# A change to a kernel

A Trainium2 kernel in raw Bass. Each change is traced through the code before it is run; then its result is given, and at the end why.

## The inputs

From the reference program:

~~~python
kernel_name = 'mk_macaron_d1_jaxref_r8_7b8864'
_drawn_inputs = setup_inputs
def setup_inputs(seed: int=0):
    np.random.seed(seed)
    _w = jnp.asarray
    def _L0_attn_setup():
        import jax, jax.numpy as jnp
        import numpy as np
        B, S, E, H, G = (2, 256, 256, 16, 4)
        D = E // H
        key = jax.random.key(seed)
        ks = jax.random.split(key, 7)
        scale = 1.0 / np.sqrt(E)
        x = jax.random.normal(ks[0], (B, S, E), dtype=jnp.float32)
        Wq = jax.random.normal(ks[1], (H, E, D), dtype=jnp.float32) * scale
        bq = jax.random.normal(ks[2], (H, D), dtype=jnp.float32) * 0.02
        Wk = jax.random.normal(ks[3], (G, E, D), dtype=jnp.float32) * scale
        bk = jax.random.normal(ks[4], (G, D), dtype=jnp.float32) * 0.02
        Wv = jax.random.normal(ks[5], (G, E, D), dtype=jnp.float32) * scale
        bv = jax.random.normal(ks[6], (G, D), dtype=jnp.float32) * 0.02
        return {'x': x, 'Wq': Wq, 'bq': bq, 'Wk': Wk, 'bk': bk, 'Wv': Wv, 'bv': bv}
    _L0_attn_in = _L0_attn_setup()
    def _L0_ffn_setup():
        import jax, jax.numpy as jnp
        import numpy as np
        H, I, E = (256, 512, 8)
        B, S = (2, 256)
        key = jax.random.key(seed)
        ks = jax.random.split(key, 5)
        scale = 0.02
        return {'hidden_states': jax.random.normal(ks[0], (B, S, H), dtype=jnp.float32), 'router_w': jax.random.normal(ks[1], (H, E), dtype=jnp.float32) * scale, 'gate_w': jax.random.normal(ks[2], (E, H, I), dtype=jnp.float32) * scale, 'up_w': jax.random.normal(ks[3], (E, H, I), dtype=jnp.float32) * scale, 'down_w': jax.random.normal(ks[4], (E, I, H), dtype=jnp.float32) * scale}
    _L0_ffn_in = _L0_ffn_setup()
    _d = {'L0_attn_x': _L0_attn_in['x'], 'L0_attn_Wq': _L0_attn_in['Wq'], 'L0_attn_bq': _L0_attn_in['bq'], 'L0_attn_Wk': _L0_attn_in['Wk'], 'L0_attn_bk': _L0_attn_in['bk'], 'L0_attn_Wv': _L0_attn_in['Wv'], 'L0_attn_bv': _L0_attn_in['bv'], 'L0_ffn_router_w': _L0_ffn_in['router_w'], 'L0_ffn_gate_w': _L0_ffn_in['gate_w'], 'L0_ffn_up_w': _L0_ffn_in['up_w'], 'L0_ffn_down_w': _L0_ffn_in['down_w']}
    _x0 = _d['L0_attn_x']
    _d['L0_attn_x'] = jax.random.normal(jax.random.fold_in(jax.random.key(seed), 1), (8, 256, 256), dtype=_x0.dtype)
    del _x0
    return _d
def setup_inputs(seed=0):
    import zlib
    import numpy as np
    out = dict(_drawn_inputs(seed))
    spreads = {}
    factors = {'L0_attn_bq': 8.0,
     'L0_attn_bk': 8.0,
     'L0_ffn_router_w': 4.376,
     'L0_ffn_gate_w': 4.08,
     'L0_ffn_up_w': 4.045,
     'L0_ffn_down_w': 4.043}
    for name, (base, spread) in spreads.items():
        noise = np.random.default_rng([zlib.crc32(name.encode()), seed]).standard_normal(out[name].shape)
        drawn = base * np.exp(spread * noise) if base else spread * noise
        out[name] = jnp.asarray(drawn.astype(out[name].dtype))
    for name, factor in factors.items():
        out[name] = (out[name] * factor).astype(out[name].dtype)
    return out
~~~

## The kernel

This version passes the check below. Parts that the changes do not touch are left out, as marked.

~~~python
from contextlib import ExitStack
import concourse.bass as bass
import numpy as np
from concourse import mybir
F32 = mybir.dt.float32
BF16 = mybir.dt.bfloat16
I32 = mybir.dt.int32
ALU = mybir.AluOpType
ACT = mybir.ActivationFunctionType
AX = mybir.AxisListType
P = 128
B, S, H = 8, 256, 256
T = B * S
NT = T // P
C = H // P
TB = S // P
NE, I = 8, 512
# ... lines 18 to 23 left out
NP = 2 * NE + 1
# ... lines 25 to 28 left out
NH, NG, D = 16, 4, 16
HG = NH // NG
# ... lines 31 to 34 left out
Q_PART = (0, 0, 0, 2, 1, 1)
K_PART = (2, 1, 0, 0, 0, 1)
KROWS = len(Q_PART) * D
EARLY = 3
WARM = 10
# ... lines 40 to 45 stand in the diff
NV = 11
XG, OB, QB, VB = NE, 4, 3, 4
FIRST_B = (5, 6)
FIRST = 5
STAGE = 8
SLOTS = 4
# ... lines 52 to 54 left out
FINAL = B - 1
NQV = 4
QW = 64
NQB = S // QW
LATE = NH // 4 * B - 7
# ... lines 60 to 62 left out
CONSTB = {"identb": P, "before": P, "ones": P, "iota": P, "toks": NT * 2, "mask": HG * P}
CONSTB_AT = dict(zip(CONSTB, np.cumsum([0] + list(CONSTB.values())[:-1]).tolist()))
CONSTB_N = sum(CONSTB.values())
# ... lines 66 to 71 stand in the diff
    return p == MIX or p >= NP
def mixed_before(p):
    return (p > MIX) + max(p - NP, 0)
def constants():
# ... lines 76 to 78 left out
    def put(a, at, name, v):
        v = np.asarray(v, np.float32).reshape(-1, np.asarray(v).shape[-1])
        a[:, at[name]:at[name] + v.shape[1]] = v
# ... lines 82 to 100 left out
    half = np.arange(QW)
    put(b, CONSTB_AT, "mask", np.tile(np.where(half[None, :] > half[:, None], NEG, 0.0), (P // QW, HG * P // QW)))
    return f, b
def macaron(nc, x, wq, bq, wkv, bk, bv, router, wall, constf, constb, onerow,
            out):
    with ExitStack() as ctx:
        def sb(name, shape, dt=F32):
            return ctx.enter_context(nc.sbuf_tensor(name, shape, dt))
        def sem(name):
            return ctx.enter_context(nc.semaphore(name))
# ... lines 111 to 122 left out
        bk_s = sb("bk_s", [NG * D, 1])
# ... lines 124 to 169 left out
        half = QB * NH * S // 2
# ... lines 171 to 183 left out
        qp = views["qp"].rearrange("p a b c -> p (a b c)").bitcast(BF16).rearrange(
            "p (r k i m q) -> p r k i m q", r=2, k=3, i=NQB, m=2)
        stage = area[:, half:half + NQ * WE].rearrange("p (q n) -> p q n", q=NQ)
        avg = area[:, 0:P]
        zeros = PTf[:, 4 * I:5 * I]
        def part(at, *shape):
# ... lines 190 to 202 left out
        k32 = sb("k32", [NG * D, S])
# ... lines 204 to 206 left out
        Qs = area[:, 0:half].bitcast(BF16).rearrange("p (r h i n) -> p r h i n", r=QB, h=NH // 2, i=NQB)
        Ks = area[:, half:full].bitcast(BF16).rearrange("p (r h s) -> p r h s", r=QB, h=NG)
        V = sb("V", [P, VB, TB, NG, 2 * D])
        mxa = sb("mxa", [P, 2, NH // 2, NQB])
        nmx = sb("nmx", [P, NH // 2, NQB], BF16)
        mT = sb("mT", [NH // 2 * NQB, P], BF16)
# ... lines 213 to 215 left out
        OT = sb("OT", [P, 2, S])
        wide = xnrT[:].rearrange("p c s -> p (c s)")[:, 0:C * SLOTS * 32].rearrange("p (c q n) -> p c q n", c=C, q=SLOTS)
# ... lines 218 to 220 left out
        at = sb("at", [P, TB, HG * D])
        bank = [ctx.enter_context(nc.psum_tensor(f"bank{i}", [P, 512], F32)) for i in range(8)]
# ... lines 223 to 225 left out
        def cstb(name):
            return cb[:, CONSTB_AT[name]:CONSTB_AT[name] + CONSTB[name]]
        ident, identb = cst("ident"), cstb("identb")
        rsf = rs[:].bitcast(F32)
        s_x = [sem(f"s_x{b}") for b in range(B)]
        s_cf = sem("s_cf")
        s_wr = sem("s_wr")
        s_cb = sem("s_cb")
# ... lines 234 to 240 stand in the diff
        s_const = sem("s_const")
        s_one = sem("s_one")
        dve = sem("dve")
        pool = sem("pool")
        s_st = [sem(f"s_st{k}") for k in range(3)]
# ... lines 246 to 251 left out
        s_ls = sem("s_ls")
# ... lines 253 to 281 left out
        a_kv = sem("a_kv")
        a_q32 = sem("a_q32")
        a_k32 = sem("a_k32")
        a_v = sem("a_v")
        a_vt = sem("a_vt")
        a_vp = sem("a_vp")
        a_qh = sem("a_qh")
# ... lines 289 to 294 stand in the diff
        a_nm = sem("a_nm")
        a_mp = sem("a_mp")
        a_ms = sem("a_ms")
        a_mq = [sem(f"a_mq{i}") for i in range(QB)]
        a_st = sem("a_st")
        a_e = sem("a_e")
# ... lines 301 to 304 left out
        a_x3 = sem("a_x3")
# ... lines 306 to 321 left out
        def ln_stats(k, i, seen):
# ... lines 323 to 331 left out
            nc.vector.tensor_scalar(rs[:, t0:t1], hv[:, t0:t1], -1.0, RSQRT_MAGIC,
                                    ALU.mult, ALU.add).then_inc(s_st[k], 1)
# ... lines 334 to 373 left out
        def ln_newton(k, i, seen, eng=nc.gpsimd):
            t0, t1 = tiles(k, i)
            v, r, n = ve[:, t0:t1], rsf[:, t0:t1], nw[:, t0:t1]
            eng.wait_ge(s_st[k], i + 1)
# ... lines 378 to 398 left out
        def round_stats_done(b, seen):
            nc.vector.wait_ge(a_x3, NG * B if b == FINAL else NG * b)
# ... lines 401 to 413 left out
        def round_guess(b, seen):
            nc.vector.wait_ge(dve, seen[0])
            nc.vector.tensor_scalar(of_round(rs[:], b), of_round(hv[:], b), -1.0, RSQRT_MAGIC,
                                    ALU.mult, ALU.add).then_inc(s_st[2], 1)
# ... lines 418 to 420 left out
        def round_newton(b, seen, *part):
            eng, steps = (nc.vector, newton_dve) if b == FINAL else (nc.gpsimd, newton)
            eng.wait_ge(s_st[2], b + 1)
# ... lines 424 to 430 left out
        def ln_apply(b, eng=nc.vector, which=range(TB)):
            done, n = (s_rs[1], 1 + (b >= 1) + (b >= 2)) if b < 5 else (s_rs[2], b - 4)
            eng.wait_ge(done, n)
            if b >= 2:
                eng.wait_ge(s_xp[1], b - 1)
                eng.wait_ge(s_xn, TB * b)
            for i in which:
                t = TB * b + i
                eng.tensor_scalar(xn[:, b % 2, i, :], xt[:, t, :], mv[:, t, 0:1], rsf[:, t:t + 1],
                                  ALU.subtract, ALU.mult).then_inc(s_xn, 1)
        def ln_transpose(k, b, ps):
            if k == 0:
                nc.tensor.wait_ge(s_x[b], 16)
            elif k == 1:
                nc.tensor.wait_ge(s_xn, TB * (b + 1))
            else:
                nc.tensor.wait_ge(a_x3, NG * (b + 1))
            src = xn[:, b % 2] if k == 1 else xt[:, TB * b:TB * b + TB]
            o = ps[:].rearrange("p (c s) -> p c s", c=C)
            for i in range(TB):
                for c in range(C):
                    last = nc.tensor.transpose(o[:, c, i * P:(i + 1) * P],
                                               src[:, i, c * P:(c + 1) * P], ident)
            last.then_inc(s_xp[k], 1)
        def ln_evacuate(k, b, ps):
            nc.scalar.wait_ge(s_xp[k], b + 1)
            dst = xnT[:, b % 2] if k < 2 else xnrT[:]
            nc.scalar.copy(dst, ps[:].rearrange("p (c s) -> p c s", c=C)).then_inc(s_xs[k], 1)
# ... lines 459 to 465 stand in the diff
        def centre_dve():
            v = nc.vector
            v.wait_ge(s_wc, 1)
# ... lines 469 to 472 left out
            v.tensor_copy(wide[:, :, 0, 0:NE], wrc[:]).then_inc(s_wc, 1)
        def spread_router(p):
            p.wait_ge(s_wc, 3)
            for q in range(1, SLOTS):
                p.tensor_copy(wide[:, :, q, NE * q:NE * q + NE], wrc[:]).then_inc(s_wc, 1)
        def round_of(b):
            return next(i for i, (b0, b1) in enumerate(LOGIT_ROUNDS) if b0 <= b < b1)
        def logits_first(b):
# ... lines 481 to 486 left out
            elif i == 0:
# ... lines 488 to 510 left out
        def logits(b, ps):
            pe = nc.tensor
            pe.wait_ge(s_xs[2], b + 1)
            for i in range(TB):
                for c in range(C):
                    last = pe.matmul(ps[:, i * NE:(i + 1) * NE], xnrT[:, c, i * P:(i + 1) * P],
                                     wrc[:, c, :], start=(c == 0), stop=(c == C - 1))
            last.then_inc(s_lp[1], 1)
        def logits_copy(b, ps):
            a = nc.scalar
            a.wait_ge(s_lp[1], b + 1)
            a.copy(lg[:, TB * b:TB * b + TB], ps[:, 0:TB * NE].rearrange("p (t e) -> p t e", e=NE)).then_inc(s_ls, 1)
        def route_scale(l, phase):
# ... lines 524 to 529 left out
            else:
                v.wait_ge(s_ls, t1 // TB)
# ... lines 532 to 540 left out
        def rows_written(eng, phase):
            if phase == 0:
                eng.wait_ge(s_rowa, 16 * BA)
            else:
                eng.wait_ge(s_rowb, 16 * (B - BA))
        def write_rows(eng, b):
            eng.wait_ge(a_x3, NG * (b + 1))
# ... lines 548 to 696 left out
        def warm(n=WARM, ps=bank[3]):
            for i in range(n):
                nc.tensor.matmul(ps[:], identb, cstb("mask"), start=True, stop=True)
        def first_ranks_pe(l, ranks, counts):
            pe = nc.tensor
            pe.wait_ge(s_oh[l], 1)
            first_counts_pe(counts)
            n = TA * NE
            o2 = oh[:].rearrange("p t e -> p (t e)")[:, 0:n]
            pe.matmul(ranks[:, 0:n], cstb("before"), o2, start=True, stop=False)
            for s in range(1, TA):
                last = pe.matmul(ranks[:, s * NE:n], cstb("ones"), o2[:, 0:n - s * NE],
                                 start=False, stop=(s == TA - 1))
            last.then_inc(s_ra[l], 1)
# ... lines 711 to 714 left out
        def first_slots_pe(l, ps):
            pe = nc.tensor
            for t in range(TA):
                if t == 0:
                    pe.wait_ge(s_ja[l], 2)
                if t == TA // 2:
                    pe.wait_ge(s_ja[l], 3)
                last = pe.matmul(ps[:, 0:NV * NE], R1[:, t, :], V1[:, t].rearrange("p k e -> p (k e)"),
                                 start=(t == 0), stop=(t == TA - 1))
            last.then_inc(s_sa[l], 1)
# ... lines 725 to 745 left out
        def tiles_over(eng, l):
            eng.wait_ge(s_us[l], 3)
# ... lines 748 to 895 left out
        def ffn_down(l, n, off):
# ... lines 897 to 904 left out
            for i in range(IC):
                at = 2 * C * I + i * H
                if n == MIX:
                    for q in range(NQ):
                        last = pe.matmul(y[SUB * q:SUB * q + SUB, :], hT[:, n % 2, i, SUB * q:SUB * q + SUB],
                                         stage[:, q, at:at + H], start=(i == 0), stop=(i == IC - 1),
                                         tile_position=(0, SUB * q))
                else:
                    last = pe.matmul(y, hT[:, n % 2, i, :],
                                     W[:, bass.ds(off + at, H)] if mixed(n) else W[:, off + at:off + at + H],
                                     start=(i == 0), stop=(i == IC - 1))
            last.then_inc(f_y[l], 1)
        def further_pe(l, j, used, off):
            pe = nc.tensor
            if j == 2 * NE + NO:
                closing_pe(l, j, off)
# ... lines 921 to 926 stand in the diff
                if mixed(j - 1):
                    ffn_transpose_hidden(l, j - 1)
# ... lines 929 to 949 stand in the diff
            for j in range(NP):
                if j == 0:
                    ffn_transpose(l, 0)
                    if l == 0:
                        warm(2, bank[2])
                    else:
                        ln_transpose(2, B - 1, bank[4])
# ... lines 957 to 964 left out
                if j + 1 < NP:
# ... lines 966 to 968 left out
                if l == 1 and j == 0:
                    logits(B - 1, bank[7])
# ... lines 971 to 977 left out
        def ffn_act(l):
            a = nc.scalar
            def copy_tile(n):
# ... lines 981 to 983 left out
                a.copy(xT[:, n % 2], bank[5][:, 0:H].rearrange("p (c s) -> p c s", c=C)).then_inc(f_xs[l], 1)
# ... lines 985 to 1103 left out
        def a_proj_q(b, ps=(bank[7], bank[7]), halves=(0, 1)):
            pe = nc.tensor
            if 0 in halves:
                pe.wait_ge(s_xs[1], b + 1)
            for m in halves:
                for c in range(C):
                    last = pe.matmul(ps[m][:, m * S:(m + 1) * S], wq_s[:, c, m * P:(m + 1) * P],
                                     xnT[:, b % 2, c, :], start=(c == 0), stop=(c == C - 1))
                last.then_inc(a_q, 1)
        def a_proj_kv(b, ps=bank[6]):
            for c in range(C):
                last = nc.tensor.matmul(ps[:, 0:S], wkv_s[:, c, :], xnT[:, b % 2, c, :],
                                        start=(c == 0), stop=(c == C - 1))
            last.then_inc(a_kv, 1)
        def a_vt_act(b, ps=bank[6]):
            a = nc.scalar
            a.wait_ge(a_kv, b + 1)
            if b >= 1:
                a.wait_ge(a_vp, b)
            a.copy(vT[NG * D:P], ps[NG * D:P, 0:S]).then_inc(a_vt, 1)
        def a_vt_pe(b, ps=bank[6]):
            nc.tensor.wait_ge(a_vt, b + 1)
            nc.tensor.wait_ge(a_k32, b + 1)
            for i in range(TB):
                last = nc.tensor.transpose(ps[:, S + i * NG * D:S + (i + 1) * NG * D],
                                           vT[NG * D:P, i * P:(i + 1) * P], ident[NG * D:P, NG * D:P])
            last.then_inc(a_vp, 1)
        def a_split_act(b, ps=(bank[7], bank[7])):
            a = nc.scalar
            if b >= 1:
                a.wait_ge(a_qr, 2 * b)
# ... lines 1135 to 1138 left out
            last.then_inc(a_q32, 1)
# ... lines 1140 to 1142 left out
        def a_high_q(b):
            a = nc.scalar
            if b >= 2:
                a.wait_ge(a_qs[(b - 2) % QB], stacks_written(b - 2))
            a.wait_ge(a_q32, b + 1)
            a.copy(qp[:, b % 2, 0], q32[:]).then_inc(a_qh, 1)
        def a_high_k(b):
            a = nc.scalar
            a.wait_ge(a_k32, b + 1)
            a.copy(kp[:, b % 2, 0], k32[:]).then_inc(a_qh, 1)
        def a_split_act3(b):
            a = nc.scalar
            a.wait_ge(a_qr, 2 * b + 1)
            a.copy(qp[:, b % 2, 1], qr[:]).then_inc(a_qm, 1)
            a.wait_ge(a_qr, 2 * b + 2)
            a.copy(kp[:, b % 2, 1], kr[:]).then_inc(a_qm, 1)
        def a_split_dve(b, ps=bank[6]):
            a_split_k(b, ps)
            a_split_v(b, ps)
        def a_split_k(b, ps=bank[6]):
            v = nc.vector
            v.wait_ge(a_kv, b + 1)
# ... lines 1165 to 1170 stand in the diff
            v.tensor_tensor(V[:, b % VB, :, :, 0:D],
                            ps[:, S:S + TB * NG * D].rearrange("p (t g d) -> p t g d", t=TB, g=NG),
                            bv_s[:].rearrange("p (g d) -> p g d", g=NG).unsqueeze(1).to_broadcast([P, TB, NG, D]),
                            ALU.add).then_inc(a_v, 1)
# ... lines 1175 to 1177 left out
        def a_rest_q(b, v=nc.vector):
            v.wait_ge(a_qh, 2 * b + 1)
            if b >= 1:
                v.wait_ge(a_ql, 2 * b)
            v.tensor_tensor(qr[:], q32[:], qp[:, b % 2, 0], ALU.subtract).then_inc(a_qr, 1)
        def a_rest_k(b, v=nc.vector):
            v.wait_ge(a_qh, 2 * b + 2)
            v.tensor_tensor(kr[:], k32[:], kp[:, b % 2, 0], ALU.subtract).then_inc(a_qr, 1)
        def a_split_dve3(b, v=nc.vector):
            v.wait_ge(a_qm, 2 * b + 1)
            v.tensor_tensor(qp[:, b % 2, 2], qr[:], qp[:, b % 2, 1], ALU.subtract).then_inc(a_ql, 1)
            v.wait_ge(a_qm, 2 * b + 2)
            v.tensor_tensor(kp[:, b % 2, 2], kr[:], kp[:, b % 2, 1], ALU.subtract).then_inc(a_ql, 1)
        def a_stack_q(eng, b, part):
            r = b % QB
            if b >= QB and part == 0:
                eng.wait_ge(a_st, 3 * NG * (b - QB + 1))
            eng.wait_ge((a_qh, a_qm, a_ql)[part], 2 * b + 1)
# ... lines 1196 to 1250 stand in the diff
            if b >= 1:
                v.wait_ge(a_mp, b)
            v.tensor_scalar(nmx[:], mxa[:, b % 2], -1.0, None, ALU.mult).then_inc(a_nm, 1)
        def a_neg_pe(b):
            pe = nc.tensor
            pe.wait_ge(a_nm, b + 1)
            pe.transpose(bankm[0:NH // 2 * NQB, 0:P], nmx[:].rearrange("p h i -> p (h i)"), identb).then_inc(a_mp, 1)
        def a_neg_copy(b):
            v = nc.vector
            v.wait_ge(a_mp, b + 1)
            if b >= 1:
                v.wait_ge(a_mq[(b - 1) % QB], 16 * ((b - 1) // QB + 1))
            v.tensor_copy(mT[:], bankm[0:NH // 2 * NQB, 0:P]).then_inc(a_ms, 1)
        def a_scores(n, u):
            pe = nc.tensor
            b, g = divmod(n, NG)
            r = b % QB
            if g == 0 and u == 0:
                pe.wait_ge(a_mq[r], 16 * (b // QB + 1))
            if n >= 1:
                pe.wait_ge(a_e, 3 * (n - 1) + u + 1)
            i0, k0 = ((0, 0), (2, 0), (2, P))[u]
            for h in range(2):
                o = bank[u][:, h * S:(h + 1) * S].rearrange("p (m i q) -> p i m q", m=2, i=2)
                last = pe.matmul(o, Ks[0:KROWS + 1, r, g, k0:k0 + P],
                                 Qs[0:KROWS + 1, r, 2 * g + h, i0:i0 + 2].rearrange("p i (m q) -> p i m q", m=2),
                                 start=True, stop=True)
            last.then_inc(a_st, 1)
        def a_exp(n, u):
# ... lines 1280 to 1283 left out
            a.activation(PT[:, n % 2, u * 512:(u + 1) * 512], bank[u][:], ACT.Exp,
                         scale=D ** -0.5).then_inc(a_e, 1)
# ... lines 1286 to 1292 left out
        def a_values(n):
            pe = nc.tensor
            b, g = divmod(n, NG)
            pe.wait_ge(a_pm, 2 * n + 2)
            pe.wait_ge(a_v, b + 1)
            if n >= 1:
                pe.wait_ge(a_os, n)
            c0 = (n % 2) * S
            early = PT[:, n % 2, 0:1024].rearrange("p (u h q) -> p h u q", u=2, h=HG)
            for h in range(HG):
                pe.matmul(bank[5][32 * h:32 * h + 32, c0:c0 + S].rearrange("p (u q) -> p u q", u=2),
                          V[:, b % VB, 0, g, :], early[:, h], start=True, stop=False, tile_position=(0, 32 * h))
            for h in range(HG):
                last = pe.matmul(bank[5][32 * h:32 * h + 32, c0 + P:c0 + S], V[:, b % VB, 1, g, :],
                                 PT[:, n % 2, 1024 + h * P:1024 + (h + 1) * P], start=False, stop=True,
                                 tile_position=(0, 32 * h))
            last.then_inc(a_o, 1)
        def a_values_copy(n):
# ... lines 1311 to 1314 left out
            a.copy(OT[:, n % 2, :], bank[5][:, (n % 2) * S:(n % 2) * S + S]).then_inc(a_os, 1)
        def heads_bank(n):
            return bank[3] if n >= LATE and n % 2 else bank[7]
        def a_heads_pe(n):
            pe = nc.tensor
            pe.wait_ge(a_os, n + 1)
            if n > LATE:
                pe.wait_ge(a_x3, n - 1)
            elif n == LATE:
                pe.wait_ge(a_am, 3 * NG * B)
            elif n >= 1:
                pe.wait_ge(a_x3, n)
            for i in range(TB):
                last = pe.transpose(heads_bank(n)[:, i * P:(i + 1) * P], OT[:, n % 2, i * P:(i + 1) * P], ident)
            last.then_inc(a_ot, 1)
# ... lines 1330 to 1338 left out
        def a_heads_add(n, seen):
            b, g = divmod(n, NG)
            nc.vector.wait_ge(dve, seen[0])
            xs = xt[:, TB * b:TB * b + TB, HG * D * g:HG * D * (g + 1)]
            nc.vector.tensor_tensor(xs, xs, at[:], ALU.add).then_inc(a_x3, 1)
        def owners(n):
# ... lines 1345 to 1347 left out
            v.tensor_scalar(own[:, n % 2, 0:P], cstb("iota"), tok, None, ALU.is_equal)
            v.tensor_scalar(own[:, n % 2, P:S], cstb("iota"), float(P), tok, ALU.add, ALU.is_equal).then_inc(s_own, 1)
        def rest_pe(n, first):
            pe = nc.tensor
            pe.wait_ge(s_own, n - (NP - 2) + 1)
            pe.wait_ge(f_o[0], n + 1)
            for i in range(TB):
                last = pe.matmul(bank[0][:, i * H:(i + 1) * H], own[:, n % 2, i * P:(i + 1) * P], ob[:, n % OB, :],
# ... lines 1356 to 1358 left out
        def rest_dve(seen):
            v = nc.vector
            v.wait_ge(s_x[0], 32)
# ... lines 1362 to 1367 stand in the diff
        @block.sync
        def _(sp):
            for b in range(B):
                sp.dma_start(xt[:, TB * b:TB * b + TB, :],
                             x[S * b:S * b + S, :].rearrange("(t p) f -> p t f", p=P)).then_inc(s_x[b], 16)
            def load_expert(e):
                n = WE // 3
                for m in range(3):
                    sp.dma_start(W[:, e * WE + m * n:e * WE + (m + 1) * n],
# ... lines 1377 to 1379 left out
            for e in range(EARLY, NE):
                sp.wait_ge(s_pace, e - EARLY + 1)
                load_expert(e)
            for dst, src in ((wq_s[:], wq.rearrange("(c p) e -> p c e", p=P)),
                             (wkv_s[:], wkv.rearrange("(c p) e -> p c e", p=P)),
                             (bq_s[:], bq), (bk_s[:], bk), (bv_s[:], bv)):
                sp.dma_start(dst, src).then_inc(s_aw, 16)
            sp.wait_ge(s_most, 1)
            sp.wait_ge(f_up[0], MIX + 1)
            for b in range(B):
                if b == 1:
                    sp.wait_ge(s_fin[0], 1)
# ... lines 1392 to 1408 stand in the diff
            a_stack_k(sp, 2, 2)
            for b in range(B):
                if b + 1 < B:
                    a_max_row(sp, b + 1)
                if b + 3 < B:
                    a_stack(sp, b + 3)
        @block.gpsimd
        def _(p):
            seen = [0]
            p.memset(wide, 0.0).then_inc(s_const, 1)
            nc.gpsimd.memset(V[:], 0.0).then_inc(s_const, 1)
            p.wait_ge(s_const, 2)
            nc.gpsimd.memset(V[:, :, :, :, D:D + 1], 1.0).then_inc(s_const, 1)
            p.wait_ge(s_const, 3)
            spread_router(p)
            zero_rows(p)
            ffn_pool(0, seen)
            ln_newton(1, 1, seen)
# ... lines 1427 to 1433 stand in the diff
            for n in range(NG * B):
                if n + 1 < NG * B:
                    a_mask(n + 1)
                b, g = divmod(n, NG)
                if g < TB and b + 4 < B:
                    ln_apply(b + 4, p, (g,))
# ... lines 1440 to 1443 left out
                if n == LATE - 2:
                    round_newton(B - 3, seen, (0, 1))
                if n == LATE - 1:
                    round_newton(B - 3, seen, (2,))
                if LATE + 2 <= n < LATE + 5:
                    round_newton(B - 2, seen, (n - LATE - 2,))
            ffn_pool(1, seen)
        @block.scalar
        def _(a):
# ... lines 1453 to 1467 left out
            ln_evacuate(1, 0, PRO_T[0])
            a_split_act(0, PRO_Q[0])
            a_high_q(0)
            a_vt_act(0, PRO_KV[0])
            a_high_k(0)
            a_split_act3(0)
            a_stack_k(a, 0, 0)
            a_stack_k(a, 0, 1)
            ln_evacuate(1, 1, PRO_T[1])
            a_split_act(1, PRO_Q[1])
            a_vt_act(1, PRO_KV[1])
            a_high_q(1)
            a_high_k(1)
            ln_evacuate(1, 2, PRO_T[2])
# ... lines 1482 to 1492 stand in the diff
            for n in range(NG * B):
                b, g = divmod(n, NG)
                more = n + 1 < NG * B
                prep = b + 3 < B
                if more:
# ... lines 1498 to 1502 left out
                if more:
# ... lines 1504 to 1509 left out
                if prep and g == 0:
                    a_split_act(b + 3)
                    a_vt_act(b + 3)
                if g == 3 and b >= 1:
                    logits_copy(b - 1, bank[6])
                if n == LATE:
# ... lines 1516 to 1518 left out
            write_rows(a, B - 1)
            ffn_act(1)
        @block.vector
# ... lines 1522 to 1528 stand in the diff
                    centre_dve()
            ln_stats(0, 0, seen)
            ln_newton(0, 0, seen, v)
# ... lines 1532 to 1554 left out
            ln_apply(0)
# ... lines 1556 to 1561 left out
            a_split_k(0, PRO_KV[0])
# ... lines 1563 to 1565 left out
            ln_apply(1)
            for t in range(t1 - TB, t1):
                ln_sums(1, t, seen)
            ln_stats(1, 2, seen)
# ... lines 1570 to 1600 stand in the diff
                    round_stats_done(b, seen)
                if g == 1 and prep:
# ... lines 1603 to 1610 stand in the diff
                    a_split_dve2(b + 3)
                if g == 1 and b + 1 < B:
# ... lines 1613 to 1620 stand in the diff
                    a_neg_dve(b + 1)
                if g == 0 and b + 5 < B:
                    round_stats_next(b, seen)
                if g == 2 and b < B - 2:
                    round_guess(b, seen)
                if n == LATE:
                    route_scale(1, 0)
                    round_stats(B - 2, seen)
                if n == LATE + 1:
                    route_choice(1, 0, seen, (0, 1))
                if n == LATE + 2:
                    route_choice(1, 0, seen, (2,))
                    first_values(1, seen)
                if n == LATE + 3:
                    first_ranks(1, seen, bank[4])
                if n == LATE + 5:
# ... lines 1637 to 1643 left out
        def _(pe):
            pe.wait_ge(s_zero, 1)
# ... lines 1646 to 1648 left out
            for b in range(B):
                if b >= 2:
                    pe.wait_ge(s_xs[0], b - 1)
                ln_transpose(0, b, bank[6 + b % 2])
                if b == 0:
                    centre_pe()
                elif b == BA + 1:
# ... lines 1656 to 1661 left out
                if b == BA + 1:
                    pe.wait_ge(s_cb, 16)
                    first_ranks_pe(0, bank[5], bank[1])
                if b == B - 1:
                    first_slots_pe(0, bank[1])
            logits_first(B - 1)
            warm(WARM_WAIT // 2, bank[2])
# ... lines 1669 to 1761 stand in the diff
    a = {k: np.asarray(v) for k, v in inputs.items()}
    cf, cbf = constants()
    import ml_dtypes
    wq = a["L0_attn_Wq"].reshape(NH // 2, 2, H, D).transpose(2, 1, 3, 0).reshape(H, -1)
    bq = a["L0_attn_bq"].reshape(NH // 2, 2, D).transpose(1, 2, 0).reshape(2, P)
    arrays = {
        "x": a["L0_attn_x"].reshape(T, H),
        "wq": np.ascontiguousarray(wq),
        "bq": np.ascontiguousarray(bq.T),
        "wkv": np.concatenate([a["L0_attn_Wk"].transpose(1, 2, 0).reshape(H, -1),
                               a["L0_attn_Wv"].transpose(1, 0, 2).reshape(H, -1)], 1),
        "bk": np.ascontiguousarray(a["L0_attn_bk"].T).reshape(NG * D, 1),
        "bv": np.ascontiguousarray(np.broadcast_to(a["L0_attn_bv"].reshape(1, -1), (P, NG * D))),
# ... lines 1775 to 1778 left out
        "onerow": np.ones((1, QB * NG * S), ml_dtypes.bfloat16),
# ... lines 1780 to 1783 left out
    out = nc.dram_tensor("out", (T, H), F32, kind="ExternalOutput").ap()
# ... lines 1785 to 1787 left out
~~~

## The check

Each version is built for the chip and then run in the instruction-level simulator with its race detector on. The run must end, and the outputs must be finite and agree with the reference within bounds. A version can fail by a data race, a semaphore race, a deadlock, NaN or inf, wrong values, a read of memory that it has not written, or a refusal by the build. The simulator fills memory that was never written with NaN and refuses most reads of bytes that still belong to an earlier tile. The race detector takes semaphore waits and drains, with what follows from them, as order. Queue order serves between TensorE's matmuls and transposes, except in the row-tile case below; on another engine it does not order a compute instruction's write after an earlier compute instruction's read, whatever the distance. It also counts as data races, when nothing orders them, two engines on one PSUM bank and 32-partition quadrant, reads included; two matmuls from different row tiles of one tiling mode into one bank and quadrant; and two Pool instructions in which different Q7 cores both read or both write the same 16 partitions, the cores being counted from each operand's start partition. A wait on an engine's compute instruction covers its earlier compute instructions. Most reads of SBUF or PSUM bytes last written under another tensor's name are refused, padding included.

## Change 1, to the kernel above

~~~diff
--- before.py
+++ after.py
@@ -40,6 +40,9 @@
 WARM_ARM = 8
 WARM_REST = 6
 DOUBLE = 5
+FIRST_HALF = 2 * NG
+AHEAD = NG + 3
+SCORES = 3 * NG + 3
 WARM_FRONT = 7
 WARM_WAIT = 12
 PHASE_TILES = ((0, TA), (TA, NT))
@@ -66,6 +69,15 @@
 def split_partitions(a, n):
     (row, p), *cols = a.ap
     return bass.AP(a.tensor, a.offset, [[row * (p // n), n], [row, p // n], [1, int(np.prod([c for _, c in cols]))]])
+def chunk(n):
+    if n < FIRST_HALF:
+        return divmod(n, 2)
+    if n < 3 * NG:
+        return n - FIRST_HALF, 2
+    return divmod(n, 3)
+def chunks(n, u):
+    at = 3 * (n + AHEAD) + u
+    return range(at, at + 1) if at < 3 * NG * B else ()
 def tile_of(p):
     return p if p < MIX or p >= NP else 2 * NE if p == MIX else p - 1
 def mixed(p):
@@ -234,7 +246,6 @@
         s_zero = sem("s_zero")
         s_lt = sem("s_lt")
         s_lc = sem("s_lc")
-        s_avg = sem("s_avg")
         s_wc = sem("s_wc")
         s_aw = sem("s_aw")
         s_w = [sem(f"s_w{e}") for e in range(NE)]
@@ -289,6 +300,7 @@
         a_qr = sem("a_qr")
         a_qm = sem("a_qm")
         a_ql = sem("a_ql")
+        a_qa = sem("a_qa")
         a_qs = [sem(f"a_qs{i}") for i in range(QB)]
         a_a = sem("a_a")
         a_am = sem("a_am")
@@ -459,7 +471,7 @@
         def centre_pe():
             pe = nc.tensor
             pe.wait_ge(s_wr, 16)
-            pe.wait_ge(s_avg, 1)
+            pe.wait_ge(s_zero, 2)
             for c in range(C):
                 last = pe.matmul(bank[5][:, 0:NE], avg, wr[:, c, :], start=(c == 0), stop=(c == C - 1))
             last.then_inc(s_wc, 1)
@@ -921,6 +933,8 @@
                 return
             with pe.If(used <= j - NP):
                 closing_pe(l, j, off)
+                if l == 0 and j == NP:
+                    attention_pe()
             with pe.Else():
                 at_j = weights_at(j - NP)
                 ffn_transpose(l, j)
@@ -929,21 +943,15 @@
                 ffn_gate_up(l, j, at_j)
                 ffn_down(l, j - 1, off)
                 further_pe(l, j + 1, used, at_j)
+                if l == 0 and j == NP:
+                    attention_pe()
         def closing_pe(l, j, off):
-            pe = nc.tensor
             if mixed(j - 1):
                 ffn_transpose_hidden(l, j - 1)
             ffn_down(l, j - 1, off)
             if l == 0:
                 rest_pe(j - 2, True)
                 rest_pe(j - 1, False)
-                warm(WARM_ARM)
-                pe.wait_ge(s_st[1], 1)
-                warm(WARM_REST)
-                pe.wait_ge(s_aw, 16 * 5)
-                ln_transpose(1, 0, PRO_T[0])
-                a_proj_q(0, PRO_Q[0])
-                a_proj_kv(0, PRO_KV[0])
         def ffn_pe(l):
             pe = nc.tensor
             offs = [(tile_of(j) % NE) * WE for j in range(NP)]
@@ -1165,6 +1173,11 @@
             if b >= 1:
                 v.wait_ge(a_qr, 2 * b)
             v.tensor_scalar(k32[:], ps[0:NG * D, 0:S], bk_s[:], None, ALU.add).then_inc(a_k32, 1)
+        def a_keys_act(b, ps):
+            a = nc.scalar
+            a.wait_ge(a_kv, b + 1)
+            a.wait_ge(a_qr, 2 * b)
+            a.activation(k32[:], ps[0:NG * D, 0:S], ACT.Identity, bias=bk_s[:]).then_inc(a_k32, 1)
         def a_split_v(b, ps=bank[6]):
             v = nc.vector
             v.wait_ge(a_vp, b + 1)
@@ -1196,55 +1209,63 @@
             third = qp[:, b % 2, part].rearrange("p i m q -> p (i m q)")
             for k in [k for k, q in enumerate(Q_PART) if q == part]:
                 eng.dma_start(Qs[k * D:k * D + D, r].rearrange("d h i n -> d (h i n)"), third).then_inc(a_qs[r], 16)
+        def a_first_q(eng, part, half):
+            i0 = NQB // 2 * (1 - half)
+            eng.wait_ge((a_qh, a_qm, a_ql)[part], 1)
+            third = qp[:, 0, part, i0:i0 + NQB // 2].rearrange("p i m q -> p (i m q)")
+            for k in [k for k, q in enumerate(Q_PART) if q == part]:
+                eng.dma_start(Qs[k * D:k * D + D, 0, :, i0:i0 + NQB // 2].rearrange("d h i n -> d h (i n)"),
+                              third).then_inc((a_qa, a_qs[0])[half], 16)
         def a_stack_k(eng, b, part):
             r = b % QB
             eng.wait_ge((a_qh, a_qm, a_ql)[part], 2 * b + 2)
             third = kp[:, b % 2, part]
             for k in [k for k, q in enumerate(K_PART) if q == part]:
-                eng.dma_start(Ks[k * D:k * D + D, r].rearrange("d g s -> d (g s)"), third).then_inc(a_qs[r], 16)
+                eng.dma_start(Ks[k * D:k * D + D, r].rearrange("d g s -> d (g s)"), third).then_inc(
+                    a_qs[r] if b else a_qa, 16)
         def a_stack(sp, b):
             for part in range(3):
                 a_stack_q(sp, b, part)
                 a_stack_k(sp, b, part)
         def stacks_written(b):
-            return 16 * (len(Q_PART) + len(K_PART)) * (b // QB + 1)
+            n = 16 * (len(Q_PART) + len(K_PART))
+            return n * (b // QB) + (16 * len(Q_PART) if b % QB == 0 else n)
         def a_max_row(sp, b):
             r = b % QB
             sp.wait_ge(a_ms, b + 1)
             sp.dma_start(Qs[KROWS:KROWS + 1, r].rearrange("o h i n -> o (h i n)"), mT[:]).then_inc(a_mq[r], 16)
-        def a_max_pe(m, u):
-            pe = nc.tensor
+        def a_max_pe(n):
+            pe = nc.tensor
+            m, u = chunk(n)
             b, g = divmod(m, NG)
             r = b % QB
-            if g == 0 and u == 0:
+            if n == 0:
+                pe.wait_ge(a_qa, 16 * (len(Q_PART) + len(K_PART)))
+            elif n == FIRST_HALF or b > 0 and g == 0 and u == 0:
                 pe.wait_ge(a_qs[r], stacks_written(b))
-            n = 3 * m + u
             if n >= 2:
                 pe.wait_ge(a_am, n - 1)
             o = bank[3 + n % 2]
-            blocks = ((3, 0, 2 * P),), ((2, 0, 2 * P), (0, 3 * QW, 2 * P)), ((1, 0, P),)
             for h in range(2):
-                for i, at, step in blocks[u]:
+                for i, at in (((3, 0),), ((2, 0),), ((1, 0), (0, 2 * QW)))[u]:
                     w = QW * (i + 1)
-                    pe.matmul(o[:, h * step + at:h * step + at + w], Qs[0:KROWS, r, 2 * g + h, i, :],
+                    pe.matmul(o[:, 2 * P * h + at:2 * P * h + at + w], Qs[0:KROWS, r, 2 * g + h, i, :],
                               Ks[0:KROWS, r, g, 0:w], start=(h == 0 and at == 0), stop=False)
-            diagonal = (slice(3 * QW, 4 * QW), slice(2 * QW, 4 * QW), slice(QW, 2 * QW))[u]
-            wide = (2 * P, 2 * P, P)[u]
-            n = diagonal.stop - diagonal.start
-            pe.matmul(o[:, 0:2 * wide].rearrange("p (h k) -> p h k", h=2)[:, :, diagonal], identb,
-                      cstb("mask")[:, 0:2 * n].rearrange("p (h k) -> p h k", h=2),
+            diagonal = (slice(3 * QW, 4 * QW), slice(2 * QW, 3 * QW), slice(QW, 3 * QW))[u]
+            w = diagonal.stop - diagonal.start
+            pe.matmul(o[:].rearrange("p (h k) -> p h k", h=2)[:, :, diagonal], identb,
+                      cstb("mask")[:, 0:2 * w].rearrange("p (h k) -> p h k", h=2),
                       start=False, stop=True).then_inc(a_a, 1)
-        def a_max_dve(m, u):
-            v = nc.vector
+        def a_max_dve(n):
+            v = nc.vector
+            m, u = chunk(n)
             b, g = divmod(m, NG)
-            n = 3 * m + u
             v.wait_ge(a_a, n + 1)
-            o = bank[3 + n % 2][:, 0:(2 * S, 2 * S, S)[u]].rearrange("p (h k) -> p h k", h=2)
+            o = bank[3 + n % 2][:].rearrange("p (h k) -> p h k", h=2)
             out = mxa[:, b % 2, 2 * g:2 * g + 2]
-            if u == 1:
-                v.tensor_reduce(out[:, :, 0], o[:, :, 3 * QW:4 * QW], AX.X, ALU.max)
-                o = o[:, :, 0:3 * QW]
-            v.tensor_reduce(out[:, :, (3, 2, 1)[u]], o, AX.X, ALU.max).then_inc(a_am, 1)
+            if u == 2:
+                v.tensor_reduce(out[:, :, 0], o[:, :, 2 * QW:3 * QW], AX.X, ALU.max)
+            v.tensor_reduce(out[:, :, 3 - u], o[:, :, 0:(4 - u) * QW], AX.X, ALU.max).then_inc(a_am, 1)
         def a_neg_dve(b):
             v = nc.vector
             v.wait_ge(a_am, 3 * NG * (b + 1))
@@ -1362,6 +1383,105 @@
             v.wait_ge(s_rest, 1)
             first = xt[:, 0:TB, :]
             link(v.tensor_tensor(first, first, bank[0][:].rearrange("p (t f) -> p t f", t=TB), ALU.add), seen)
+        def attention_pe():
+            pe = nc.tensor
+            warm(WARM_ARM)
+            pe.wait_ge(s_st[1], 1)
+            warm(WARM_REST)
+            pe.wait_ge(s_aw, 16 * 5)
+            ln_transpose(1, 0, PRO_T[0])
+            a_proj_q(0, PRO_Q[0])
+            a_proj_kv(0, PRO_KV[0])
+            warm(WARM_REST)
+            pe.wait_ge(a_qr, 2)
+            warm(WARM_REST)
+            ln_transpose(1, 1, PRO_T[1])
+            a_vt_pe(0, PRO_KV[0])
+            warm(2)
+            a_proj_q(1, PRO_Q[1])
+            a_proj_kv(1, PRO_KV[1])
+            pe.wait_ge(s_one, 16)
+            for n in range(3 * AHEAD):
+                a_max_pe(n)
+                if n == 0:
+                    a_vt_pe(1, PRO_KV[1])
+                if n == 3:
+                    ln_transpose(1, 2, PRO_T[2])
+                if n == 5:
+                    pe.wait_ge(a_q32, 1)
+                    a_proj_q(2, PRO_Q[2], (0,))
+                if n == 7:
+                    a_proj_q(2, PRO_Q[2], (1,))
+                if n == 9:
+                    pe.wait_ge(a_v, 1)
+                    pe.wait_ge(a_k32, 1)
+                    a_proj_kv(2, PRO_KV[2])
+                if 3 * NG - 2 <= n < SCORES:
+                    warm(2, bank[0])
+                if n == 3 * NG - 1:
+                    a_neg_pe(0)
+                    a_vt_pe(2, PRO_KV[2])
+                if n == 3 * NG + 1:
+                    pe.wait_ge(a_q32, 3)
+                    ln_transpose(1, 3, PRO_T[3])
+                if n == SCORES:
+                    warm(3, bank[0])
+                    pe.wait_ge(a_v, 3)
+                    for i in range(3):
+                        a_scores(0, i)
+            for n in range(NG * B):
+                b, g = divmod(n, NG)
+                if n + 1 < NG * B:
+                    a_scores(n + 1, 0)
+                for c in chunks(n, 0):
+                    a_max_pe(c)
+                if n + 1 < NG * B:
+                    a_scores(n + 1, 1)
+                if g == 1 and b + 3 < B:
+                    a_vt_pe(b + 3)
+                if g == 2 and b >= 1:
+                    pe.wait_ge(a_ms, min(b + 2, B))
+                    if b >= 2:
+                        pe.wait_ge(s_ls, b - 1)
+                    ln_transpose(2, b - 1, bank[6])
+                if g == 3 and b >= 1:
+                    logits(b - 1, bank[6])
+                for c in chunks(n, 1):
+                    a_max_pe(c)
+                if n + 1 < NG * B:
+                    a_scores(n + 1, 2)
+                if g == 1:
+                    if b >= 2:
+                        pe.wait_ge(s_ls, b - 1)
+                    pe.wait_ge(a_v, min(b + 4, B))
+                    if b + 1 < B:
+                        a_neg_pe(b + 1)
+                a_values(n)
+                for c in chunks(n, 2):
+                    a_max_pe(c)
+                if g == 0 and b + 3 < B:
+                    if n >= 2:
+                        pe.wait_ge(a_x3, n - 1)
+                    a_proj_q(b + 3)
+                    a_proj_kv(b + 3)
+                if g == 0 and b == B - 3:
+                    pe.wait_ge(s_ls, b - 1)
+                    warm(5, bank[6])
+                if n == LATE + 2:
+                    first_ranks_pe(1, bank[4], bank[4][:, P:])
+                if n == LATE + 4:
+                    first_slots_pe(1, bank[4][:, P:])
+                if n >= 1:
+                    pe.wait_ge(a_q32, min(b + 4, B))
+                    a_heads_pe(n - 1)
+                if g == 3 and b + 4 < B:
+                    pe.wait_ge(a_ms, b + 2)
+                    if b >= 1:
+                        pe.wait_ge(s_ls, b)
+                    ln_transpose(1, b + 4, bank[6])
+            a_heads_pe(NG * B - 1)
+            pe.wait_ge(s_ls, B - 1)
+            ffn_pe(1)
         PRO_T = (bank[6], bank[0], bank[6], bank[7])
         PRO_Q = ((bank[7], bank[4]), (bank[1], bank[1]), (bank[7], bank[7]))
         PRO_KV = (bank[5], bank[2], bank[5])
@@ -1392,17 +1512,21 @@
                 sp.dma_start(xt[:, TB * b:TB * b + TB, :],
                              x2d[S * b:S * b + S, :].rearrange("(t p) f -> p t f", p=P)).then_inc(s_x[b], 16)
             sp.dma_start(Ks[KROWS:KROWS + 1].rearrange("o r g s -> o (r g s)"), onerow).then_inc(s_one, 16)
-            a_stack_q(sp, 0, 0)
-            a_stack_q(sp, 0, 1)
-            a_stack_q(sp, 0, 2)
+            a_first_q(sp, 0, 0)
+            a_first_q(sp, 1, 0)
+            a_first_q(sp, 2, 0)
             a_stack_k(sp, 0, 2)
+            a_first_q(sp, 0, 1)
+            a_first_q(sp, 1, 1)
+            a_first_q(sp, 2, 1)
             a_stack_q(sp, 1, 0)
             a_stack_q(sp, 1, 1)
             a_stack_k(sp, 1, 1)
             a_stack_q(sp, 1, 2)
             a_stack_k(sp, 1, 2)
+            a_max_row(sp, 0)
             a_stack_q(sp, 2, 0)
-            a_max_row(sp, 0)
+            a_stack_k(sp, 2, 0)
             a_stack_q(sp, 2, 1)
             a_stack_k(sp, 2, 1)
             a_stack_q(sp, 2, 2)
@@ -1427,7 +1551,6 @@
             ln_newton(1, 2, seen)
             a_split_dve2(1, p)
             a_split_dve3(1, p)
-            ln_apply(3, p)
             a_split_dve2(2, p)
             a_split_dve3(2, p)
             a_mask(0)
@@ -1482,11 +1605,11 @@
             a_split_act3(1)
             a_stack_k(a, 1, 0)
             a_split_act(2, PRO_Q[2])
-            a_vt_act(2, PRO_KV[2])
+            a_keys_act(2, PRO_KV[2])
             a_high_q(2)
             a_high_k(2)
+            a_vt_act(2, PRO_KV[2])
             a_split_act3(2)
-            a_stack_k(a, 2, 0)
             ln_evacuate(1, 3, PRO_T[3])
             for u in range(3):
                 a_exp(0, u)
@@ -1522,7 +1645,7 @@
         def _(v):
             seen = [0]
             v.memset(R1[:, 0:4, :], 0.0).then_inc(s_zero, 1)
-            v.memset(avg, 1.0 / H).then_inc(s_avg, 1)
+            v.memset(avg, 1.0 / H).then_inc(s_zero, 1)
             for t in range(*tiles(0, 0)):
                 ln_sums(0, t, seen)
                 if t == 1:
@@ -1570,31 +1693,25 @@
             v.wait_ge(s_const, 3)
             a_split_v(0, PRO_KV[0])
             a_split_k(1, PRO_KV[1])
-            for m in range(NG + 3):
-                for u in range(3):
-                    a_max_dve(m, u)
-                    if (m, u) == (0, 0):
-                        ln_apply(2)
-                    if (m, u) == (0, 2):
-                        a_split_v(1, PRO_KV[1])
-                    if (m, u) == (2, 1):
-                        a_split_k(2, PRO_KV[2])
-                    if (m, u) == (3, 0):
-                        a_split_v(2, PRO_KV[2])
-                    if (m, u) == (NG - 1, 2):
-                        a_neg_dve(0)
-                        a_neg_copy(0)
+            for n in range(3 * AHEAD):
+                a_max_dve(n)
+                if n == 2:
+                    ln_apply(2)
+                if n == 3 * NG - 1:
+                    a_neg_dve(0)
+                    a_neg_copy(0)
+                    a_split_v(1, PRO_KV[1])
+                    ln_apply(3)
+                    a_split_v(2, PRO_KV[2])
             for n in range(NG * B):
                 b, g = divmod(n, NG)
-                m = n + NG + 3
-                more = m < NG * B
                 prep = b + 3 < B
                 if g == 1 and prep:
                     a_split_k(b + 3)
                 if n >= 2:
                     a_heads_sum(n - 2, seen)
-                if more:
-                    a_max_dve(m, 0)
+                for c in chunks(n, 0):
+                    a_max_dve(c)
                 if n >= 2:
                     a_heads_div(n - 2, seen)
                 if g == 2 and 1 <= b < B - 2:
@@ -1603,8 +1720,8 @@
                     a_split_v(b + 3)
                 if n >= 2:
                     a_heads_add(n - 2, seen)
-                if more:
-                    a_max_dve(m, 1)
+                for c in chunks(n, 1):
+                    a_max_dve(c)
                 if g == 2 and b < B - 2:
                     round_aggr(b, seen)
                 if g == 1 and prep:
@@ -1613,8 +1730,8 @@
                     a_neg_copy(b + 1)
                 if g == 2 and b < B - 2:
                     round_eps(b, seen)
-                if more:
-                    a_max_dve(m, 2)
+                for c in chunks(n, 2):
+                    a_max_dve(c)
                 if g == 2 and b < B - 2:
                     round_half(b, seen)
                 if g == 0 and b + 1 < B:
@@ -1669,93 +1786,6 @@
             logits_pick(2)
             warm(WARM_WAIT // 2, bank[2])
             ffn_pe(0)
-            ln_transpose(1, 1, PRO_T[1])
-            a_vt_pe(0, PRO_KV[0])
-            a_proj_q(1, PRO_Q[1])
-            a_proj_kv(1, PRO_KV[1])
-            pe.wait_ge(s_one, 16)
-            for m in range(NG + 3):
-                for u in range(3):
-                    a_max_pe(m, u)
-                    if (m, u) == (0, 1):
-                        a_vt_pe(1, PRO_KV[1])
-                    if (m, u) == (0, 2):
-                        ln_transpose(1, 2, PRO_T[2])
-                    if (m, u) == (1, 1):
-                        pe.wait_ge(a_q32, 1)
-                        a_proj_q(2, PRO_Q[2], (0,))
-                    if (m, u) == (1, 2):
-                        a_proj_q(2, PRO_Q[2], (1,))
-                    if (m, u) == (2, 0):
-                        pe.wait_ge(a_v, 1)
-                        pe.wait_ge(a_k32, 1)
-                        a_proj_kv(2, PRO_KV[2])
-                    if (m, u) == (2, 2):
-                        a_vt_pe(2, PRO_KV[2])
-                    if m == NG - 1 or m == NG or (m, u) == (NG + 1, 0):
-                        warm(1, bank[0])
-                    if (m, u) == (NG - 1, 2):
-                        a_neg_pe(0)
-                    if (m, u) == (NG, 1):
-                        pe.wait_ge(a_q32, 3)
-                        ln_transpose(1, 3, PRO_T[3])
-                    if (m, u) == (NG + 1, 0):
-                        for i in range(3):
-                            a_scores(0, i)
-            for n in range(NG * B):
-                b, g = divmod(n, NG)
-                m = n + NG + 3
-                if n + 1 < NG * B:
-                    a_scores(n + 1, 0)
-                if m < NG * B:
-                    a_max_pe(m, 0)
-                if n + 1 < NG * B:
-                    a_scores(n + 1, 1)
-                if g == 1 and b + 3 < B:
-                    a_vt_pe(b + 3)
-                if g == 2 and b >= 1:
-                    pe.wait_ge(a_ms, min(b + 2, B))
-                    if b >= 2:
-                        pe.wait_ge(s_ls, b - 1)
-                    ln_transpose(2, b - 1, bank[6])
-                if g == 3 and b >= 1:
-                    logits(b - 1, bank[6])
-                if m < NG * B:
-                    a_max_pe(m, 1)
-                if n + 1 < NG * B:
-                    a_scores(n + 1, 2)
-                if g == 1:
-                    if b >= 2:
-                        pe.wait_ge(s_ls, b - 1)
-                    pe.wait_ge(a_v, min(b + 4, B))
-                    if b + 1 < B:
-                        a_neg_pe(b + 1)
-                a_values(n)
-                if m < NG * B:
-                    a_max_pe(m, 2)
-                if g == 0 and b + 3 < B:
-                    if n >= 2:
-                        pe.wait_ge(a_x3, n - 1)
-                    a_proj_q(b + 3)
-                    a_proj_kv(b + 3)
-                if g == 0 and b == B - 3:
-                    pe.wait_ge(s_ls, b - 1)
-                    warm(5, bank[6])
-                if n == LATE + 2:
-                    first_ranks_pe(1, bank[4], bank[4][:, P:])
-                if n == LATE + 4:
-                    first_slots_pe(1, bank[4][:, P:])
-                if n >= 1:
-                    pe.wait_ge(a_q32, min(b + 4, B))
-                    a_heads_pe(n - 1)
-                if g == 3 and b + 4 < B:
-                    pe.wait_ge(a_ms, b + 2)
-                    if b >= 1:
-                        pe.wait_ge(s_ls, b)
-                    ln_transpose(1, b + 4, bank[6])
-            a_heads_pe(NG * B - 1)
-            pe.wait_ge(s_ls, B - 1)
-            ffn_pe(1)
 def kernel(**inputs):
     import concourse.bacc as bacc
     from concourse.bass_utils import run_bass_kernel_spmd
~~~

### Trace

1. Hunks in order.
- Constants `FIRST_HALF`=8, `AHEAD`=7, `SCORES`=15. New `chunk` and `chunks`.
- `s_avg` goes; `s_zero` now counts two memsets. New semaphore `a_qa`.
- `further_pe` calls the new `attention_pe` in both branches at l=0, j=NP. `closing_pe` loses its tail.
- `a_keys_act` writes k32 from bank 5 on ScalarE.
- `a_first_q` splits the batch 0 Q stack into i=2,3 (`a_qa`) and i=0,1 (`a_qs[0]`). K of batch 0 counts on `a_qa`. `stacks_written` changes.
- `a_max_pe` and `a_max_dve` have new column layouts in banks 3 and 4.
- SP, Pool, ACT, DVE and PE are reordered: `ln_apply(3)` moves to DVE, `a_stack_k(2,0)` to SP.

2. `s_zero`. Both memsets are on DVE, R1 first, then avg. PE waits for 1 at its start and `centre_pe` waits for 2. One strict FIFO engine makes both increments, so value 1 means R1 and 2 means avg too. Any further user of `s_zero` in left-out lines cannot be seen.

3. Semaphore totals. `XG, OB, QB, VB = NE, 4, 3, 4` gives QB=3. `a_qa` receives six DMAs from `a_first_q(.,.,0)` and six from K (3 on ACT for part 0, 2 on ACT for part 1, 1 on SP), so 192. `a_max_pe(0)` waits for 16*(6+6)=192, the full count. `a_qs[0]` gets 96 for batch 0, then 192 each for batches 3 and 6: 96, 288, 480. `stacks_written` gives 0+96, 192+96, 384+96. For b=1, 2, 4 it gives 192, 192, 384. All agree. Batch 3 increments of `a_qs[0]` need `a_qh` from `a_high_q(3)`, later on ACT than the 96 wait, and `a_st`≥12, later than the PE's 96 wait.

4. The split DMA. Destination `Qs[16 rows, 0, :, i0:i0+2]` is [16, 8, 256]; source is [128, 256] with partition = d*8+h. Both hold 32768 elements in the same order, and i,n merge because they are contiguous. Half 0 gives i0=2, half 1 gives i0=0. Destination and source shapes already differed (16x4096 against 128x512), so the form is of the accepted kind.

5. Is i=0 or 1 read before it is written? `chunk`: n=0..7 gives m=0..3 with u=0,1, blocks 3 and 2 only. n=8..11 gives u=2, blocks 1 and 0, and n==8 waits `a_qs[0]`≥96. n=12 gives (4,0), batch 1, wait `a_qs[1]`≥192. n=95 gives (31,2). `chunks(n,u)` starts at 21 and stops below 96. All blocks are covered once.

6. PSUM layout. u=2: block 1 at columns 256h+0..128, block 0 at 256h+128..192. Start is set only for h=0, at=0, which clears the whole bank's bits; later columns find clear bits and overwrite, as the Trainium skill states for two groups sharing a bank (PSUM). The mask matmul covers 64:192, both diagonals, all of it written, so it accumulates. u=0 uses 192:256, u=1 uses 128:192. The mask is periodic in 64 columns. DVE reduces 128:192 to slot 0 and 0:128 to slot 1; u=0 takes 256 to slot 3, u=1 takes 192 to slot 2. Values match.

7. Could `a_high_q(2)` overwrite qp[:,0] while half 0 is still being read? It waits only for `a_qs[0]`≥96. But it also waits `a_q32`≥3, which follows `a_split_act(2)`, which needs the projection that PE issues at n=5 and 7, after its `a_qa`≥192 wait. kp parts are covered likewise through `a_kv`≥3 at n=9. Pool's `a_split_dve3(2)` follows `a_qm`≥5 from ACT. The wait ahead of `a_max_pe(0)` closes all of these, the exact wait inside `a_split_act` standing in left-out lines.

8. `a_keys_act(2)`. It reads bank 5 partitions 0..63 with bias `bk_s` [64,1], starts 0, legal on ScalarE. `bk_s` is loaded before PE's `s_aw` wait, which precedes `a_kv`. k32's earlier readers are `a_high_k(1)` on ACT and `a_rest_k(1)` on Pool. ACT queue order does not serve, but `a_qr`≥4 follows `a_rest_k(1)`, which waited `a_qh`≥4 and so covers `a_high_k(1)`. Increments of `a_k32` by DVE, ACT, DVE are ordered: ACT's third follows `a_k32`≥2 in `a_high_k(1)`, and DVE's fourth waits `a_qr`≥6. Bank 5's reader `a_split_v(0)` is covered by `a_v`≥1 at n=9; `a_vt_pe(2)` waits `a_vt`≥3 and `a_k32`≥3.

9. Deadlock among the prologues. PE's `a_qr`≥2 needs `a_rest` of batch 0, whose call is left out; its inputs need only `a_proj_q(0)` and `a_proj_kv(0)`, issued earlier. DVE's first wait on `a_vt_pe(0)` is `a_split_v(0)`, after that point. At n=3 PE needs `ln_apply(2)`, which DVE runs after chunk 2. At n=11 PE runs `a_neg_pe(0)`, then `a_vt_pe(2)`, needing ACT through `a_vt_act(2)`: `a_kv`≥3 (n=9), `a_qs[0]`≥96 (SP, ahead of `a_max_row(0)`), `a_vp`≥2 (n=0). DVE then runs `a_neg_copy(0)`, `a_split_v(1)`, `ln_apply(3)` (`s_xp[1]`≥2, `s_xn`≥6), `a_split_v(2)`. PE's n=12 and 13 need `a_am` 11 and 12, already counted. n=13's transpose needs `s_xn`≥8 from `ln_apply(3)`. n=14 needs `a_am`≥13, after `a_split_v(2)`. No cycle.

10. SP: `a_max_row(0)` waits `a_ms`≥1, and everything leading to n=11 was issued before it. `a_stack_q(2,0)`, `a_stack_k(2,0)` follow and are wanted only by chunk 24, main loop n=1. `a_scores(0,0)` at n=15 waits `a_mq[0]`≥16. It proceeds.

11. Banks. Warm-ups in bank 0 from n=10 follow `a_proj_q(1)`, which waited `s_xs[1]`≥2, the evacuation of bank 0. Bank 1 and bank 2 at `a_scores(0)`: `a_q32`≥3 and `a_v`≥3 cover `a_split_act(1)`, `a_split_v(1)`. Bank 7 is covered by `a_q32`≥3 at n=13. Bank 4's batch 0 Q half was read before `a_qh`, hence before `a_qa`. `bankm` is defined in left-out lines; `a_mq[0]` follows its copy anyway.

12. `ln_apply(3)` on DVE. xn[:,1] was read by `ln_transpose(1,1)`, covered by `s_xp[1]`≥2. Pool's `ln_apply(4)` waits `s_xn`≥8. xt of batch 3 is rewritten much later, after PE chains from `s_xn`.

13. Control flow. `attention_pe` is emitted in both branches at j=NP and ends in `ffn_pe(1)`, so either branch runs it once; deeper recursion has j>NP and l=1 fails `l == 0`. `PRO_T` is bound before the engine blocks. If 2*NE+NO equalled NP the early return would skip it; NO is left out, though an Else that goes on to j+1 suggests more. Anything left out after `further_pe` in `ffn_pe` would now run after attention on PE.

14. Weighing. No fault is found in printed lines. The riskiest new access is ACT's rewrite of qp[:,0] against the half-0 DMAs, closed by `pe.wait_ge(a_qa, ...)` before the batch 2 projection. What remains is the nested-branch emission and the left-out lines. The forecast is a pass.

Verdict before the run: it passes the check (chance of passing: 80 in 100).

### Result

The version passed the check.

## Why change 1 passed

A near version failed with a data race:

~~~text
PsumBankConflict: PSUM bank conflict (core 0): Activation READ(bank0) and the earlier PE WRITE(bank0) both use PSUM bank 0, partitions 0-31, and nothing orders them: the earlier instruction is PE instruction #702 and engine Activation is only synchronized with PE instructions through #686.
Prior Instruction I-5961 :  PE Matmult out=[dt.float32@bank0_set:[[512, 128], [1, 512]]] in=[dt.bfloat16@cb_set+544:[[1056, 128], [1, 512]], dt.bfloat16@cb_set:[[1056, 128], [1, 128]]] start_tensor_calc=True stop_tensor_calc=True tile_size=(128, 128) tile_position=(0, 0) 
[cut]
~~~

From that version to this one:

~~~diff
--- before.py
+++ after.py
@@ -1417,5 +1417,5 @@
                     pe.wait_ge(a_k32, 1)
                     a_proj_kv(2, PRO_KV[2])
-                if n >= 3 * NG - 2:
+                if 3 * NG - 2 <= n < SCORES:
                     warm(2, bank[0])
                 if n == 3 * NG - 1:
~~~

The easiest place to break was bank 0 at the end of the warm-up window. `a_scores(0, i)` runs at n == `SCORES` = 3*4+3 = 15 and puts the first scores into `bank[0]`. `a_exp(0, 0)` on ScalarE then reads that bank, while PE goes on with chunks 16 to 20 (`3 * AHEAD` = 21).

In the passing version `if 3 * NG - 2 <= n < SCORES:` limits `warm(2, bank[0])` to n = 10..14, and `warm(3, bank[0])` stands ahead of the scores. The next bank 0 write in PE order is `a_scores(1, 0)`, which waits on `a_e`.

The near version's `if n >= 3 * NG - 2:` adds ten warm matmuls at n = 16..20, with no wait on `a_e`. The message names a warm matmul (512 columns from `cb_set`, into bank 0) against an Activation read; the reader is likely `a_exp(0, 0)`. A count fits: taking #686 as the last matmul of `a_scores(0, 0)`, four more score matmuls, chunk 16 (3), two warms, chunk 17 (5) and two warms end at #702.

The deciding rule is stated by the check, the message and the Trainium skill's PSUM page: two engines may not use one bank and quadrant unordered. The unordered warms could also replace the scores before they are read.

On a chip. No chip run of this version is shown, and a pass in the simulator leaves that open.

The trace in hindsight. The forecast was right. Steps 3, 5, 9 and 11 carry the pass, and their semaphore totals and chunk numbers recount correctly. Step 11 closed only the opening of the bank 0 window ("Warm-ups in bank 0 from n=10 follow `a_proj_q(1)`"). It never tested the closing edge, `n < SCORES`, against `a_exp(0, 0)`, which is where the near version broke, so the reasons were incomplete. Step 7 leaned on the unseen wait in `a_split_act`, step 9 on the unseen call that feeds `a_qr`, step 11 on `bankm`, and step 13 on `NO` and left-out lines of `ffn_pe`. The pass settles the doubt about emission in nested branches for this check only.

To carry over. When filler matmuls are placed in a loop that also issues the first real write to their PSUM bank, check both edges of the window: the earlier reader before the first filler, and the other engine's read of the real data before any later filler.
